# A change to a kernel

A Trainium2 kernel in raw Bass. Each change is traced through the code before it is run; then its result is given, and at the end why.

## The inputs

From the reference program:

~~~python
kernel_name = 'mk_xattn_ffn_d2_seqx_r8_82fae3'
~~~

The reference program's inputs, by name, type and shape:

~~~text
x: float32 [64, 128, 128]
ctx_1024: float32 [64, 120, 128]
L0_xattn_W: float32 [128, 128]
L0_xattn_b: float32 [128]
L0_ffn_gate_w: float32 [128, 8]
L0_ffn_sh_gate: float32 [128, 256]
L0_ffn_sh_up: float32 [128, 256]
L0_ffn_sh_down: float32 [256, 128]
L0_ffn_rt_gate: float32 [8, 128, 256]
L0_ffn_rt_up: float32 [8, 128, 256]
L0_ffn_rt_down: float32 [8, 256, 128]
L1_xattn_Wq: float32 [128, 128]
L1_xattn_bq: float32 [128]
L1_xattn_Wk: float32 [128, 128]
L1_xattn_bk: float32 [128]
L1_xattn_Wv: float32 [128, 128]
L1_xattn_bv: float32 [128]
L1_ffn_W_in: float32 [2040, 128]
L1_ffn_b_in: float32 [2040]
L1_ffn_W_out: float32 [128, 2040]
~~~

## The kernel

This version passes the check below. Parts that the changes do not touch are left out, as marked.

~~~python
from contextlib import ExitStack
import numpy as np
import concourse.bass as bass
from concourse import mybir
F32 = mybir.dt.float32
F32R = mybir.dt.float32r
BF16 = mybir.dt.bfloat16
I32 = mybir.dt.int32
ALU = mybir.AluOpType
ACT = mybir.ActivationFunctionType
AX = mybir.AxisListType
P = 128
B = 64
KEYS = 120
G = 4
NG = B // G
W = G * P
KW = G * KEYS
XB = 4
E = 8
FI = 256
FC = FI // P
HALVES = 2
HGS = (8, 8)
G0 = (0, 8)
HG = HGS[0]
HBS = tuple(G * n for n in HGS)
B0 = tuple(G * n for n in G0)
HTILES = tuple(n + E for n in HBS)
HRS = tuple(n // G for n in HTILES)
R0 = (0, HRS[0])
NR = sum(HRS)
HR = HRS[0]
MB, MT = HBS[0], HTILES[0]
QUADS = ((0, 4), (4, 4), (8, 4), (12, 4))
TREES = 8
DEPTH = 7
BIG = float(2.0 ** 40)
EPS = 1e-5
SCALE = float(P) ** -0.5
# ... lines 41 to 55 left out
    before = np.triu(np.ones((P, P), np.float32), 1) - 1.0
    rank = np.broadcast_to(np.arange(E, 0, -1, dtype=np.float32), (P, E))
    tile = np.broadcast_to(np.arange(MT, dtype=np.float32), (P, MT))
    pack = np.broadcast_to(float(E) ** (np.arange(MT, dtype=np.float32) % G), (P, MT))
# ... lines 60 to 64 left out
C_ID, C_IN, C_LV, C_BEF = 0, P, 2 * P, 3 * P
C_RANK = 4 * P
C_TILE = C_RANK + E
C_PACK = C_TILE + MT
C_KEEP = C_PACK + MT
C_END = C_KEEP + E * B
def program(nc, x, ctx_kv, ctx_t, w0, b0, gate, sh_gate, sh_up, sh_down, rt_gate, rt_up, rt_down,
            wq_t, bq, wk_t, bk, wv, bv, w_in, b_in, w_out, const, out):
    x_sorted = [nc.dram_tensor(f"x_sorted{h}", (HTILES[h] * P, P), F32, kind="Internal").ap() for h in range(HALVES)]
    y_sorted = [nc.dram_tensor(f"y_sorted{h}", ((HTILES[h] - 1) * P, P), F32, kind="Internal").ap() for h in range(HALVES)]
    rows2 = nc.dram_tensor("rows2", (B, P, P), F32, kind="Internal").ap()
    with ExitStack() as ctx:
        def sb(name, shape, dt=F32):
            return ctx.enter_context(nc.sbuf_tensor(name, shape, dt))
        def sem(name):
            return ctx.enter_context(nc.semaphore(name))
        def sems(name, n):
            return [sem(f"{name}{i}") for i in range(n)]
        X = sb("X", [P, B * P])
        KT = sb("KT", [P, B * KEYS])
        V = sb("V", [KEYS, B * P])
        WA = sb("WA", [P, C_RANK])
# ... lines 87 to 89 left out
        before = sb("before", [P, P], BF16)
        all_ones = sb("all_ones", [P, P], BF16)
        W0 = sb("W0", [P, P])
        WQT = sb("WQT", [P, P])
        WKT = sb("WKT", [P, P])
        WQC = sb("WQC", [P, P])
        WM = sb("WM", [P, P])
        WV = sb("WV", [P, P])
        GATE = sb("GATE", [P, E])
        W0C = sb("W0C", [P, P])
        SGU = sb("SGU", [P, 2 * FI])
        SD = sb("SD", [P, FC * P])
# ... lines 102 to 113 left out
        SCORE = sb("SCORE", [P, B])
        POS = sb("POS", [P, B], I32)
        EXPERTS = sb("EXPERTS", [P, NR], I32)
        LG = sb("LG", [P, MB * E])
# ... lines 118 to 125 left out
        PS = ctx.enter_context(nc.psum_tensor("PS", [P, 8 * 512], F32))
        TREE_W, EXPERT_W = 4 * 2 * TREES * P, E * 2 * FI + E * FC * P
        WORK = TREE_W + EXPERT_W
        ARENA = WORK + 10728
        arena_base = -(-nc.sbuf_base // 32) * 32
        ctx.enter_context(nc.sbuf_tensor("arena", [P, ARENA + 8], F32))
        class Cut:
            def __init__(self, start, end):
                self.at, self.end = start, end
            def take(self, name, n, parts=P, dt=F32):
                size = n if dt != BF16 else n // 2
                t = nc.alloc_sbuf_tensor_at(name, [parts, n], dt, offset=arena_base + 4 * self.at)
                self.at += -(-size // 8) * 8
                assert self.at <= self.end, name
                return t[:, :]
            def two(self, name, n, parts=P, dt=F32):
                return [self.take(f"{name}{i}", n, parts, dt) for i in range(2)]
        def bank(i, n=512, parts=P):
            return PS[0:parts, 512 * i:512 * i + n]
        IDENT = WA[:, C_ID:C_ID + P]
        COUNTS_IN = ((bank(3, HBS[0] * E), bank(0, HBS[0] * E)),
                     (bank(7, HBS[1] * E), bank(7, 2 * HBS[1] * E)[:, HBS[1] * E:]))
        NODES = 2 * TREES * P
# ... lines 149 to 162 left out
        WGU = cut.take("WGU", E * 2 * FI)
        WD = cut.take("WD", E * FC * P)
# ... lines 165 to 175 left out
        LGT = cut.take("LGT", W)
# ... lines 177 to 224 left out
        cast_done, zero_done, zeroed, half_done, ones_done, tree_hi, tree_split = (
            sem(n) for n in ("cast_done", "zero_done", "zeroed", "half_done", "ones_done", "tree_hi", "tree_split"))
# ... lines 227 to 236 left out
        top_done, route_step, r_oh, r_cnt, r_read, scored, placed, routed, dve_passed, pool_passed = (
            sem(n) for n in ("top_done", "route_step", "r_oh", "r_cnt", "r_read", "scored", "placed", "routed",
                             "dve_passed", "pool_passed"))
        k_act, k_scaled, k_in, scattered = sem("k_act"), sem("k_scaled"), sems("k_in", XB), sems("scattered", XB)
# ... lines 241 to 254 left out
        def cols(a, start, n):
            return a[:, start:start + n] if isinstance(start, int) else a[:, bass.ds(start, n)]
        def tile(a, j, n=P):
            return a[:, j * n:(j + 1) * n]
        def by_tile(a, n=P):
            return a.rearrange("p (t n) -> p t n", n=n)
        def slots(tensors, r, h, n=G):
            return tensors[h][bass.ds((r - R0[h]) * W, n * P), :].rearrange("(t p) d -> p t d", p=P)
        def et(a):
            return a.rearrange("p (e t) -> p e t", e=E)
        def rows_of(k):
            return late_rows[k - HG - XB] if k >= HG + XB else xs[k % XB]
        def all_scattered(eng, units):
            for v in range(XB):
                eng.wait_ge(scattered[v], 16 * G * len(range(v, units, XB)))
        def experts_of(eng, r):
            word = eng.value_load(cols(EXPERTS, r, 1)[0:1, :], min_val=0, max_val=E ** G - 1)
            return [(word // E ** t) % E for t in range(G)]
        def first(g):
            return isinstance(g, int) and g == 0
        def below(g, n):
            return isinstance(g, int) and g < n
        def last(g, n):
            return isinstance(g, int) and g >= NG - n
        def near_end(r):
            return isinstance(r, int) and r >= NR - 2
        def pair_tiles(r, v):
            return 1 if v and isinstance(r, int) and r in (HR - 1, NR - 1) else 2
        def unit_tiles(r):
            return 2 + pair_tiles(r, 1)
        DVE_TREE = 1
        ROUTES = {HG - 1: "choose0", HG: "choose0", HG + 2: "choose1", HG + 3: "count", NG + 1: "pack", NG + 2: "all"}
        SCATTER_FROM = HG + 4
        CALLS = [0, 6, 12, 18, 24, 30, 32]
        SCALED_IN = {HG + 4: (1, 2), HG + 5: (3,), HG + 6: (4, 5), HG + 7: (6,), HG + 8: (7,)}
        def phase_a(body):
            def stage(n):
                return n if 0 <= n < NG else None
            for f in range(NG + 3):
                k = f - SCATTER_FROM
                body(stage(f), stage(f - 1), stage(f - 2), stage(f - 3), f % 2,
                     range(CALLS[k], CALLS[k + 1]) if 0 <= k < len(CALLS) - 1 else (), ROUTES.get(f),
                     SCALED_IN.get(f, ()))
        def turned_by_act(g):
            return HG + 1 <= g <= HG + 2
        def quad_of(m):
            return [q for q, (start, n) in enumerate(QUADS) if start <= m < start + n][0]
        def ends_quad(m):
            return m is not None and m + 1 in [start + n for start, n in QUADS]
        def half_of(q):
            return 0 if QUADS[q][0] < HG else 1
        V_POOL = HG + 4
        FIRST_EARLY = HR + 2
        def c_bank(h, n, b):
            return 7 if below(h, n) else b
        def phase_c(eng, body):
            body(0, 0, None)
            with eng.Fori(0, NG // 2 - 2) as i:
                body(2 * i + 1, 1, i)
                body(2 * i + 2, 0, i)
            for g in range(NG - 3, NG):
                body(g, g % 2, (g - 1) // 2)
        FIRST_W = [(b0c[:, :], b0.rearrange("(p a) -> p a", a=1)), (W0[:, :], w0),
                   (WA[:, C_ID:C_IN], const[:, C_ID:C_IN])]
        ATT_W = [(WQT[:, :], wq_t), (WKT[:, :], wk_t), (bqc[:, :], bq.rearrange("(p a) -> p a", a=1)),
                 (bkc[:, :], bk.rearrange("(p a) -> p a", a=1)), (WV[:, :], wv),
                 (bvr[:, :], bv.partition_broadcast(KEYS))]
        LATE_W = [(SGU[:, 0:FI], sh_gate), (SGU[:, FI:], sh_up),
# ... lines 323 to 325 left out
        def _(sp):
# ... lines 327 to 329 left out
            def load_group(g, u):
                sp.dma_start(by_tile(cols(X, g * W, W)),
                             x[bass.ds(g * G, G), :, :].rearrange("b s d -> s b d")).then_inc(x_in[u], 16)
                sp.dma_start(by_tile(ctxT[u], KEYS),
                             ctx_t[bass.ds(g * G, G), :, :].rearrange("b d s -> d b s")).then_inc(ct_in[u], 16)
            def load_context(g, u):
                sp.dma_start(by_tile(ctx_rows[u]),
                             ctx_kv[bass.ds(g * G, G), :, :].rearrange("b s d -> s b d")).then_inc(c_in[u], 16)
            load_group(0, 0)
            sp.wait_ge(w_att, 16 * len(ATT_W))
            load_group(1, 1)
            for g in range(2):
# ... lines 342 to 347 left out
            def zero_slots(h, start):
                n = HTILES[h] // 2
                sp.dma_start(x_sorted[h][start * P:(start + n) * P, :].rearrange("(t p) d -> p t d", p=P),
                             zeros.unsqueeze(1).to_broadcast([P, n, P])).then_inc(zeroed, 16)
            def load_later(g):
                if g == 4:
# ... lines 354 to 370 left out
            def load_rows(k):
                v, i = k % XB, k // XB
                if k >= HG + XB:
                    sp.wait_ge(a_g_ps, NG)
                elif i:
                    sp.wait_ge(scattered[v], 16 * G * i)
                sp.wait_ge(a_rows, 16 * (k + 1))
                sp.dma_start(by_tile(rows_of(k)), rows2[k * G:(k + 1) * G, :, :].rearrange("b s d -> s b d")
                             ).then_inc(late_in[v] if k >= HG + XB else k_in[v], 16)
            def a_body(g):
                if g < NG - 2:
                    sp.wait_ge(a_pv_ps, g + 1)
                    load_context(g + 2, g % 2)
                if g < NG - 3:
                    sp.wait_ge(a_k1_ps, g + 2)
                    load_group(g + 3, (g + 1) % 2)
                sp.wait_ge(a_xn2, g + 1)
                sp.dma_start(rows2[g * G:(g + 1) * G, :, :].rearrange("b s d -> s b d"),
                             by_tile(xn2)).then_inc(a_rows, 16)
# ... lines 390 to 406 left out
            def r_load(r, u, h):
                sp.dma_start(by_tile(xs_in[u]),
                             slots(x_sorted, r, h)).then_inc(r_in[u], 16)
            def r_next(r, u, h):
                sp.wait_ge(r_xT_ps, r + 1)
                r_load(r + 2, u, h)
# ... lines 413 to 430 left out
            sp.wait_ge(a_rows, 16 * NG)
            sp.wait_ge(zeroed, 16 * 4)
        @block.gpsimd
        def _(pool):
# ... lines 435 to 439 left out
            def rstd(s, g, mv_done, ve_done, rs_done):
                pool.wait_ge(mv_done, g + 1)
                pool.tensor_tensor(ve[:, s, :], mv[:, s, :, 1], eps[:, :], ALU.add).then_inc(ve_done, 1)
                pool.wait_ge(ve_done, g + 1)
                pool.tensor_tensor(rs[:, s, :], ve[:, s, :], neg_half[:, :], ALU.pow).then_inc(rs_done, 1)
            def scale(k):
                v = k % XB
                rows = by_tile(rows_of(k))
                if k >= HG + XB:
                    pool.wait_ge(late_in[v], 16)
                else:
                    pool.wait_ge(k_in[v], 16 * (k // XB + 1))
                pool.tensor_tensor(rows, rows,
                                   SCORE[:, k * G:(k + 1) * G].unsqueeze(2).to_broadcast([P, G, P]),
                                   ALU.mult).then_inc(k_scaled, 1)
            def scatter(t, h, end):
                k = t // G
                v = k % XB
                if h and t % G == 2 and k + 2 < end:
                    scale(k + 2)
                if 0 < k < HG:
                    pool.wait_ge(k_act, k)
                else:
                    pool.wait_ge(k_scaled, k - HG + 2 if h else 1)
                pool.sem_inc(pool_passed, 1)
                pool.indirect_dma_start(x_sorted[h], bass.IndirectOffsetOnAxis(ap=POS[:, t:t + 1], axis=0),
                                        tile(rows_of(k), t % G), None).then_inc(scattered[v], 16)
            def a_body(f, g, l, m, u, calls=(), route=None, rows=()):
                if f is not None:
                    rstd(0, f, a_mv1, a_ve1, a_rs1)
                if calls and calls[0] == 0:
                    pool.wait_ge(zeroed, 16 * 4)
                    pool.wait_ge(placed, 1)
                half = (len(calls) + 1) // 2
                for t in calls[:half]:
                    scatter(t, 0, HG)
                if g is not None and g < V_POOL:
                    pool.wait_ge(a_v, g + 1)
                    row = by_tile(cols(V, g * W, W))
                    pool.tensor_tensor(row, row, bvr[:, :].unsqueeze(1).to_broadcast([KEYS, G, P]),
                                       ALU.add).then_inc(a_vb, 1)
                if g is not None:
                    rstd(1, g, a_mv2, a_ve2, a_rs2)
                for t in calls[half:]:
                    scatter(t, 0, HG)
                if route == "count":
                    pool.wait_ge(scored, 1)
                    scale(0)
            phase_a(a_body)
            pool.wait_ge(scored, 2)
            scale(HG)
            scale(HG + 1)
            pool.wait_ge(placed, 2)
            for t in range(B0[1], B):
                scatter(t, 1, NG)
            def gather(h, u, half):
                pool.tensor_copy(idx[:, u, :], cols(POS, h * G, G)).then_inc(c_idx, 1)
                pool.wait_ge(c_idx, h + 1)
                pool.sem_inc(pool_passed, 1)
                for j in range(G):
                    pool.indirect_dma_start(tile(ys[u], j), None, y_sorted[half],
                                            bass.IndirectOffsetOnAxis(ap=idx[:, u, j:j + 1], axis=0)
                                            ).then_inc(y_in[u], 16)
            all_scattered(pool, NG)
            for u in range(2):
                pool.wait_ge(r_out[u], 16 * (len(range(u, HR, 2)) + 1))
            gather(0, 0, 0)
            gather(1, 1, 0)
# ... lines 508 to 511 left out
            for u in range(2):
                pool.wait_ge(r_out[u], 16 * (NR // 2 + 1))
            def c_body(g, u, half):
                if not last(g, 2):
                    rstd(0, g + 2, c_mv3, c_ve3, c_rs3)
                    if not last(g, 3):
                        gather(g + 3, 1 - u, half)
                if not last(g, 1):
                    rstd(1, g + 1, c_mv4, c_ve4, c_rs4)
            c_body(0, 0, 0)
            with pool.Fori(0, HG // 2 - 2) as i:
                c_body(2 * i + 1, 1, 0)
                c_body(2 * i + 2, 0, 0)
            with pool.Fori(HG // 2 - 2, NG // 2 - 2) as i:
                c_body(2 * i + 1, 1, 1)
                c_body(2 * i + 2, 0, 1)
# ... lines 528 to 530 left out
        def _(act):
            for weights, done in ((FIRST_W, w_id), (ATT_W, w_att)):
                for dst, src in weights:
                    act.dma_start(dst, src).then_inc(done, 16)
            def r_evac_x(r, u):
                act.wait_ge(r_xT_ps, r + 1)
                act.activation(xsT[u], bank(0), ACT.Copy).then_inc(r_xT, 1)
            def score(h):
                act.wait_ge(top_done, (2, 4)[h])
                act.activation(SCORE[:, B0[h]:B0[h] + HBS[h]], top[:, 0:HBS[h]], ACT.Sigmoid).then_inc(scored, 1)
            def scale(k):
                v = k % XB
                act.wait_ge(k_in[v], 16 * (k // XB + 1))
                for j in range(G):
                    i = act.activation(tile(xs[v], j), tile(xs[v], j), ACT.Identity,
                                       scale=SCORE[:, k * G + j:k * G + j + 1])
                i.then_inc(k_act, 1)
            def evac_keys(f):
                act.wait_ge(a_k1_ps, f + 1)
                if first(f):
                    act.wait_ge(m_done, 1)
                act.activation(cols(KT, f * KW, KW), bank(0, KW), ACT.Identity, bias=bmc[:, :]).then_inc(a_k1, 1)
            def a_body(f, g, l, m, u, calls=(), route=None, rows=()):
                if m is not None:
                    q = quad_of(m)
                    at = (m - QUADS[q][0]) * 32
                    act.wait_ge(a_g_ps, m + 1)
                    if q and at == 0:
                        act.wait_ge(a_lgT_ps, q)
                    act.activation(LGT[at:at + 32, :], bank(2, W, 32), ACT.Copy).then_inc(a_gT, 1)
                if g is not None:
                    act.wait_ge(a_max, g + 1)
                    if not first(g):
                        act.wait_ge(a_pT_ps, g)
                        act.wait_ge(a_x1, g)
                    for j in range(G):
                        i = act.activation(tile(prob, j, KEYS), tile(bank(1, KW), j, KEYS), ACT.Exp,
                                           bias=nmax[:, j:j + 1], accum_out=ssum[:, j:j + 1])
                    i.then_inc(a_exp, 1)
                if first(g):
                    evac_keys(0)
                if l is not None:
                    act.wait_ge(a_x2T_ps, l + 1)
                    if not first(l):
                        act.wait_ge(a_g_ps, l)
                    act.activation(xn2T_h, bank(2), ACT.Copy).then_inc(a_x2h, 1)
                if f is not None:
                    act.wait_ge(a_k0_ps, f + 1)
                    act.activation(K0T, bank(0, KW), ACT.Copy).then_inc(a_k0, 1)
                    if g is not None and turned_by_act(g):
                        act.wait_ge(a_pT_ps, g + 1)
                        act.activation(probT, bank(1, W, KEYS), ACT.Copy).then_inc(a_pT, 1)
                    if route == "count":
                        act.wait_ge(r_cnt, 1)
                        act.activation(et(counts), by_tile(COUNTS_IN[0][1], E).rearrange("p t e -> p e t"), ACT.Copy)
                        act.activation(ahead, COUNTS_IN[0][0], ACT.Copy).then_inc(r_read, 1)
                        score(0)
                for k in rows:
                    scale(k)
                if f is not None:
                    act.wait_ge(a_xnT_ps, f + 1)
                    act.activation(xnT, bank(2), ACT.Identity, bias=1.0).then_inc(a_xnT, 1)
                if l is not None:
                    act.wait_ge(s_gu_ps, l + 1)
                    if not first(l):
                        act.wait_ge(s_y_ps, l)
                    act.activation(s_act, PS[:, 4 * 512:6 * 512], ACT.Silu).then_inc(s_sil, 1)
                if f is not None and f < V_POOL:
                    act.wait_ge(a_v_ps, f + 1)
                    act.activation(cols(V, f * W, W), bank(3, W, KEYS), ACT.Copy).then_inc(a_v, 1)
                if f is not None and not first(f):
                    evac_keys(f)
                if route == "all":
                    score(1)
                    r_evac_x(0, 0)
            phase_a(a_body)
            def c_xnT_evac(h):
                act.wait_ge(c_xnT_ps, h + 1)
                if not first(h):
                    act.wait_ge(c_s_ps, h)
                act.activation(xn3T, bank(c_bank(h, 2, 5)), ACT.Identity, bias=1.0).then_inc(c_xnT, 1)
            def c_softmax(h):
                act.wait_ge(c_shift, h + 1)
                act.activation(prob1, prob1, ACT.Exp, scale=SCALE).then_inc(c_exp, 1)
            def c_pT_evac(h):
                act.wait_ge(c_pT_ps, h + 1)
                if not first(h):
                    act.wait_ge(c_pv_ps, h)
                act.activation(prob1T, bank(c_bank(h, 1, 5), W, KEYS), ACT.Copy).then_inc(c_pT, 1)
            def c_x4_high(h):
                act.wait_ge(c_x4T_ps, h + 1)
                act.activation(x4T_h, bank(7), ACT.Copy).then_inc(c_x4h, 1)
            def r_silu(r, v):
                n = pair_tiles(r, v)
                act.wait_ge(r_gu_ps, 2 * r + v + 1)
                pair = by_tile(PS[:, 512 * (1 + 2 * v):512 * (1 + 2 * v + n)], 512)
                act.activation(by_tile(sg[v][:, 0:n * FI], FI), pair[:, :, 0:FI], ACT.Silu).then_inc(r_sg, 1)
            def r_evac_y(r, u, stores, h):
                act.wait_ge(r_y_ps, 2 * r + 2)
                act.wait_ge(r_out[u], 16 * (stores + 1))
                n = unit_tiles(r)
                act.activation(yo[u][:, 0:n * P], bank(6, n * P), ACT.Copy).then_inc(r_y, 1)
                act.wait_ge(r_y, r + 1)
                act.dma_start(slots(y_sorted, r, h, n),
                              by_tile(yo[u][:, 0:n * P])).then_inc(r_out[u], 16)
            def r_body(r, u, stores):
# ... lines 637 to 669 left out
            def t_acc_evac(g):
                act.wait_ge(t_out, 2 * TREES * (g + 1))
                if not first(g):
                    act.wait_ge(t_acc, g)
                act.activation(accT, bank(4), ACT.Copy).then_inc(t_accT, 1)
# ... lines 675 to 692 left out
        def _(pe):
            def turn(dst, src, rows, n, signal):
                for j in range(G):
                    i = pe.transpose(dst[0:n, j * rows:(j + 1) * rows], tile(src, j, n), IDENT[0:rows, 0:rows])
                i.then_inc(signal, 1)
            def r_turn(r, u):
                pe.wait_ge(r_in[u], 16 * (r // 2 + 1))
                turn(bank(0), xs_in[u], P, P, r_xT_ps)
            def r_gate_up(q, v, r, u):
                pe.wait_ge(r_xT, r + 1)
                pe.wait_ge(r_w, q + 1)
                if not below(q, 2):
                    pe.wait_ge(r_act, q - 1)
                for t in range(pair_tiles(r, v)):
                    for n in range(2 * FC):
                        i = pe.matmul(tile(bank(1 + 2 * v + t), n), tile(w_now[v], 2 * FC * t + n),
                                      tile(xsT[u], 2 * v + t), start=True, stop=True)
                i.then_inc(r_gu_ps, 1)
            def s_down(start, n=2):
                for j in range(start, start + n):
                    for c in range(FC):
                        i = pe.matmul(tile(bank(3), j), s_act[:, c * W + j * P:c * W + (j + 1) * P],
                                      SD[:, c * P:(c + 1) * P], start=(c == 0), stop=(c == FC - 1))
                return i
            def a_count(h):
                if h == 0:
                    pe.wait_ge(cast_done, 1)
                    pe.wait_ge(ones_done, 1)
                    pe.wait_ge(s_add, HG + 1)
                pe.wait_ge(r_oh, h + 1)
                some = onehot_b[:, 0:HBS[h] * E]
                pe.matmul(COUNTS_IN[h][0], before[:, :], some, start=True, stop=True)
                if h:
                    pe.matmul(et(COUNTS_IN[h][1]), all_ones[:, :], some.rearrange("p (t e) -> p e t", e=E),
                              start=True, stop=True).then_inc(r_cnt, 1)
                else:
                    pe.matmul(COUNTS_IN[h][1], all_ones[:, :], some, start=True, stop=True).then_inc(r_cnt, 1)
            def merge_weights():
                pe.wait_ge(m_step, 4)
                pe.matmul(bank(4, P), WKT[:, :], WQC[:, :], start=True, stop=True)
                pe.matmul(PS[:, 512 * 5:512 * 5 + 1], WQC[:, :], bkc[:, :], start=True, stop=True).then_inc(m_ps, 1)
            def project_keys(f, u):
                pe.wait_ge(ct_in[u], 16 * (f // 2 + 1))
                if first(f):
                    pe.wait_ge(w0_step, 4)
                else:
                    pe.wait_ge(a_k1, f)
                pe.matmul(bank(0, KW), W0C[:, :], ctxT[u], start=True, stop=True).then_inc(a_k0_ps, 1)
            def a_body(f, g, l, m, u, calls=(), route=None, rows=()):
                if g is not None:
                    pe.wait_ge(a_xnT, g + 1)
                    pe.wait_ge(a_k0, g + 1)
                    if not first(g):
                        pe.wait_ge(a_x1, g)
                    for j in range(G):
                        i = pe.matmul(tile(bank(1, KW), j, KEYS), tile(xnT, j), tile(K0T, j, KEYS),
                                      start=True, stop=True)
                    i.then_inc(a_s_ps, 1)
                if first(g):
                    merge_weights()
                    pe.wait_ge(m_done, 1)
                    pe.matmul(bank(0, KW), WM[:, :], ctxT[0], start=True, stop=True).then_inc(a_k1_ps, 1)
                elif f is not None:
                    project_keys(f, u)
                if route == "all":
                    pe.wait_ge(a_gT, NG)
                    turn(bank(5), LGT, P, P, a_lgT_ps)
# ... lines 760 to 763 left out
                if l is not None:
# ... lines 765 to 768 left out
                    turn(bank(2), xn2, P, P, a_x2T_ps)
                if route == "all":
                    s_down(2, 1)
                    a_count(1)
# ... lines 773 to 775 left out
                elif m is not None:
                    s_down(2).then_inc(s_y_ps, 1)
                if route == "all":
                    pe.wait_ge(w_exp, 48)
                    pe.wait_ge(routed, 1)
# ... lines 781 to 807 left out
                if f is not None:
                    pe.wait_ge(a_xn, f + 1)
                    if first(f):
                        pe.wait_ge(w_id, 16 * len(FIRST_W))
                    else:
                        pe.wait_ge(a_xnT, f)
# ... lines 814 to 826 left out
                if f is not None:
# ... lines 828 to 831 left out
                    if first(f):
                        pe.wait_ge(w_att, 16 * len(ATT_W))
                    for j in range(G):
                        i = pe.matmul(tile(bank(3, W, KEYS), j), tile(ctxT[u], j, KEYS), WV[:, :],
# ... lines 836 to 842 left out
                if l is not None:
                    if first(l):
                        pe.wait_ge(gate_done, 1)
                    pe.wait_ge(a_xnT, f + 1 if f is not None else NG)
                    pe.matmul(bank(2), GATE_hl, xn2T_h, start=True, stop=False)
                    pe.matmul(bank(2), GATE_hl, xn2T_l, start=False, stop=True).then_inc(a_g_ps, 1)
            first_experts = []
            phase_a(a_body)
            def c_turn_x(h):
                pe.wait_ge(c_xn3, h + 1)
                if below(h, 2) and h:
                    pe.wait_ge(c_x4l, h)
                turn(bank(c_bank(h, 2, 5)), xn_c, P, P, c_xnT_ps)
            def c_scores(h):
                pe.wait_ge(c_xnT, h + 1)
                for j in range(G):
                    i = pe.matmul(tile(bank(7, KW), j, KEYS), tile(xn3T, j), cols(KT, h * KW + j * KEYS, KEYS),
                                  start=True, stop=True)
                i.then_inc(c_s_ps, 1)
            def c_turn_prob(h):
                pe.wait_ge(c_exp, h + 1)
                turn(bank(c_bank(h, 1, 5), W, KEYS), prob1, P, KEYS, c_pT_ps)
            def c_values(h):
                pe.wait_ge(c_pT, h + 1)
                if first(h):
                    pe.wait_ge(a_vb, V_POOL)
                if not below(h, 2):
                    pe.wait_ge(t_res, h - 1)
                for j in range(G):
                    i = pe.matmul(tile(bank(c_bank(h, 1, 6)), j), tile(prob1T, j), cols(V, h * W + j * P, P),
                                  start=True, stop=True)
                i.then_inc(c_pv_ps, 1)
            def c_turn_x4(h):
                pe.wait_ge(c_xn4, h + 1)
                turn(bank(7), xn_c, P, P, c_x4T_ps)
            pe.wait_ge(s_add, NG)
            pe.wait_ge(a_rows, 16 * NG)
            def r_down(r, v, experts):
                pe.wait_ge(r_act, 2 * r + v + 1)
                for t in range(pair_tiles(r, v)):
                    for c in range(FC):
                        i = pe.matmul(tile(bank(6), 2 * v + t), tile(ract[v], FC * t + c),
                                      cols(WD, experts[2 * v + t] * (FC * P) + c * P, P), start=(c == 0), stop=(c == FC - 1))
                i.then_inc(r_y_ps, 1)
# ... lines 887 to 938 left out
            def t_path(g, p):
                pe.wait_ge(t_dec, TREES * g + p + 1)
                pe.matmul(bank(2 * (p % 2)), anc_in[:, :], dec[p % 2], start=False, stop=True,
                          skip_group_check=True).then_inc(t_mask, 1)
                pe.matmul(bank(2 * (p % 2) + 1), anc_lv[:, :], dec[p % 2], start=False, stop=True,
                          skip_group_check=True).then_inc(t_mask, 1)
            def t_output(g, p):
                q = TREES * g + p
                if p == 0 and not first(g):
                    pe.wait_ge(t_accT, g)
                for c in range(2):
                    pe.wait_ge(t_lo, 2 * q + c + 1)
                    hi, lo = tile(wout_h, 2 * p + c), tile(wout_l, 2 * p + c)
                    act_h, act_l = tile(sil_h[p % 2], c, W), tile(sil_l[p % 2], c, W)
                    pe.matmul(bank(4), lo, act_h, start=(p == 0 and c == 0), stop=False)
                    pe.matmul(bank(4), hi, act_l, start=False, stop=False)
                    pe.matmul(bank(4), hi, act_h, start=False,
                              stop=(p == TREES - 1 and c == 1)).then_inc(t_out, 1)
            def c_body(g, u, stores):
                for p in range(TREES):
# ... lines 959 to 991 left out
        def _(dve):
            def stats(s, g, st_done, mv_done):
                dve.sem_inc(dve_passed, 1)
                for j in range(G):
                    i = dve.bn_stats(st[:, s, j, :], cols(X, g * W + j * P, P))
                i.then_inc(st_done, 1)
                dve.wait_ge(st_done, g + 1)
                dve.sem_inc(dve_passed, 1)
                for j in range(G):
                    i = dve.bn_aggr(mv[:, s, j, :], st[:, s, j, :])
                i.then_inc(mv_done, 1)
            def normalise(s, g, rs_done, dst, done):
                dve.wait_ge(rs_done, g + 1)
                for j in range(G):
                    i = dve.tensor_scalar(tile(dst, j), cols(X, g * W + j * P, P), mv[:, s, j, 0:1],
                                          rs[:, s, j:j + 1], ALU.subtract, ALU.mult)
                i.then_inc(done, 1)
            def cast_constants():
                dve.wait_ge(w_late, 16 * len(LATE_W))
                dve.tensor_copy(anc_in[:, :], WA[:, C_IN:C_IN + P])
                dve.tensor_copy(anc_lv[:, :], WA[:, C_LV:C_LV + P])
                dve.tensor_copy(before[:, :], WA[:, C_BEF:C_BEF + P]).then_inc(cast_done, 1)
            def split_trees_high():
                dve.wait_ge(w_tree, 32)
                dve.tensor_copy(win_h, win_f)
                dve.tensor_copy(wout_h, wout_f).then_inc(tree_hi, 1)
            def split_trees_low(lo, f32, hi):
                dve.wait_ge(tree_hi, 1)
                dve.tensor_tensor(lo, f32, hi.bitcast(F32), ALU.subtract).then_inc(tree_split, 1)
            def split_shared():
                dve.wait_ge(w_late, 16 * len(LATE_W))
                dve.tensor_copy(SGU_h, SGU[:, :]).then_inc(s_w_hi, 1)
                dve.wait_ge(s_w_hi, 1)
                dve.tensor_tensor(SGU_l, SGU[:, :], SGU_h.bitcast(F32), ALU.subtract).then_inc(s_w, 1)
            def centre(weights, step_done, k, w, b, bd, dst):
                dve.wait_ge(weights, 16 * len(FIRST_W if k else ATT_W))
                dve.tensor_scalar(bd[:, :], b[:, :], 1.0 / P, None, ALU.mult).then_inc(step_done, 1)
                dve.bn_stats(wst[:, k, :], w[:, :]).then_inc(step_done, 1)
                dve.wait_ge(step_done, 2)
                dve.bn_aggr(wmv[:, k, :], wst[:, k, :]).then_inc(step_done, 1)
                dve.wait_ge(step_done, 3)
                dve.tensor_scalar(dst[:, :], w[:, :], wmv[:, k, 0:1], bd[:, 0:1], ALU.subtract, ALU.add).then_inc(step_done, 1)
            def split_gate():
                dve.wait_ge(w_late, 16 * len(LATE_W))
                dve.wait_ge(zero_done, 1)
                dve.tensor_copy(GATE_hl, zeros).then_inc(gate_step, 1)
                dve.wait_ge(gate_step, 1)
                dve.tensor_copy(GATE_hl[:, 0:E], GATE[:, :]).then_inc(gate_step, 1)
                dve.wait_ge(gate_step, 2)
                dve.tensor_tensor(GATE_hl[:, E:2 * E], GATE[:, :], GATE_hl[:, 0:E].bitcast(F32),
                                  ALU.subtract).then_inc(gate_done, 1)
            def take_logits(m, b):
                q = quad_of(m)
                n = QUADS[q][1]
                dve.wait_ge(a_lgT_ps, q + 1)
                src = bank(b).rearrange("p (j k x) -> p j k x", j=G, k=G)
                start = (QUADS[q][0] - G0[half_of(q)]) * G * E
                dst = LG[:, start:start + n * G * E].rearrange("p (k j e) -> p j k e", k=n, j=G)
                dve.tensor_copy(dst, src[:, :, 0:n, 0:E]).then_inc(lg_step, 1)
                dve.wait_ge(lg_step, q + 1)
                dve.tensor_tensor(dst, dst, src[:, :, 0:n, E:2 * E], ALU.add).then_inc(a_lg, 1)
            def r_weights(r, v, experts):
                if not below(r, 1):
                    dve.wait_ge(r_gu_ps, 2 * r + v - 1)
                for t in range(pair_tiles(r, v)):
                    i = dve.tensor_copy(tile(w_now[v], t, 2 * FI),
                                        cols(WGU, experts[2 * v + t] * (2 * FI), 2 * FI))
                i.then_inc(r_w, 1)
            def take_merged():
                dve.wait_ge(m_ps, 1)
                dve.tensor_copy(WM[:, :], bank(4, P))
                dve.tensor_copy(bmc[:, :], PS[:, 512 * 5:512 * 5 + 1]).then_inc(m_done, 1)
            def add_shared(m):
                if m is not None:
                    dve.wait_ge(s_y_ps, m + 1)
                    row = cols(X, m * W, W)
                    dve.tensor_tensor(row, row, bank(3), ALU.add).then_inc(s_add, 1)
            def a_body(f, g, l, m, u, calls=(), route=None, rows=()):
                if g is not None:
                    dve.wait_ge(a_s_ps, g + 1)
                    dve.tensor_reduce(nmax[:, :], by_tile(bank(1, KW), KEYS), AX.X, ALU.max,
                                      negate=True).then_inc(a_max, 1)
                if first(g):
                    take_merged()
                if l is not None:
                    if not first(l):
                        dve.wait_ge(a_x2T_ps, l)
                        dve.wait_ge(a_rows, 16 * l)
                    normalise(1, l, a_rs2, xn2, a_xn2)
                if f is not None:
                    dve.wait_ge(x_in[u], 16 * (f // 2 + 1))
                    stats(0, f, a_st1, a_mv1)
                if route == "all":
                    take_logits(m, 5)
                    a_choose(3)
# ... lines 1087 to 1090 left out
                    r_weights(0, 1, now)
                if route == "pack":
                    a_choose(2)
                else:
                    add_shared(m)
                if g is not None:
# ... lines 1097 to 1102 left out
                    dve.wait_ge(a_x2h, l + 1)
                    dve.tensor_tensor(xn2T_l, bank(2), xn2T_h.bitcast(F32), ALU.subtract).then_inc(a_x2l, 1)
                if first(f):
                    centre(w_id, w0_step, 1, W0, b0c, b0d, W0C)
                if f is not None:
                    if not first(f):
                        dve.wait_ge(a_xnT_ps, f)
                    normalise(0, f, a_rs1, xn, a_xn)
                if first(f):
                    centre(w_att, m_step, 0, WQT, bqc, bqd, WQC)
                if f is not None and ends_quad(m):
                    take_logits(m, 0)
                if g is not None:
                    dve.wait_ge(a_rec, g + 1)
                    dve.wait_ge(a_pv_ps, g + 1)
                    for j in range(G):
                        row = cols(X, g * W + j * P, P)
                        i = dve.scalar_tensor_tensor(out=row, in0=tile(bank(1), j), scalar=srec[:, j:j + 1],
                                                     in1=row, op0=ALU.mult, op1=ALU.add)
                    i.then_inc(a_x1, 1)
                    dve.wait_ge(a_x1, g + 1)
                    stats(1, g, a_st2, a_mv2)
                if f is not None and f >= V_POOL:
                    dve.wait_ge(a_v_ps, f + 1)
                    dve.tensor_tensor(by_tile(cols(V, f * W, W)), by_tile(bank(3, W, KEYS)),
                                      bvr[:, :].unsqueeze(1).to_broadcast([KEYS, G, P]), ALU.add).then_inc(a_v, 1)
                if route == "count":
                    dve.wait_ge(r_read, 1)
                    a_first_slots(0)
                if route == "pack":
                    add_shared(m)
                    a_pack(0)
                if l is not None:
                    dve.wait_ge(s_sil, l + 1)
                    dve.tensor_tensor(s_act, s_act, PS[:, 6 * 512:8 * 512], ALU.mult).then_inc(s_act_d, 1)
                if route == "choose0":
                    choose_tops(0) if f == HG - 1 else choose_experts(0)
                if route == "choose1":
                    a_choose(1)
                if route == "count":
                    a_slots(0)
                if first(g):
                    cast_constants()
                    split_shared()
                    split_gate()
            steps = [0]
            def step(ins):
                steps[0] += 1
                ins.then_inc(route_step, 1)
                dve.wait_ge(route_step, steps[0])
            def te(a):
                return a.rearrange("p (t e) -> p t e", e=E)
            def over_e(a, n):
                return a.unsqueeze(2).to_broadcast([P, n, E])
            rank = c_rout[:, 0:E]
            tile_no = c_rout[:, E:E + MT]
            pack = c_rout[:, C_PACK - C_RANK:C_KEEP - C_RANK]
            keeps = [c_rout[:, C_KEEP - C_RANK + E * B0[h]:C_KEEP - C_RANK + E * (B0[h] + HBS[h])] for h in range(HALVES)]
            def quad_cols(q):
                start, n = (QUADS[q][0] - G0[half_of(q)]) * G, QUADS[q][1] * G
                return (n, *(a[:, start * E:(start + n) * E] for a in (LG[:, :], lead, onehot, onehot_b)),
                        top[:, start:start + n], best[:, start:start + n])
            def choose_tops(q):
                n, lg, ld, oh, oh_b, tp, bs = quad_cols(q)
                if q == 0:
                    dve.wait_ge(w_late, 16 * len(LATE_W))
                if q == 2:
                    dve.wait_ge(scored, 1)
                dve.wait_ge(a_lg, q + 1)
                dve.tensor_reduce(tp, te(lg), AX.X, ALU.max).then_inc(top_done, 1)
                dve.wait_ge(top_done, q + 1)
                step(dve.tensor_tensor(te(ld), te(lg), over_e(tp, n), ALU.is_ge))
                step(dve.tensor_tensor(te(ld), te(ld), rank.unsqueeze(1).to_broadcast([P, n, E]), ALU.mult))
            def choose_experts(q):
                n, lg, ld, oh, oh_b, tp, bs = quad_cols(q)
                step(dve.tensor_reduce(bs, te(ld), AX.X, ALU.max))
                step(dve.tensor_tensor(te(oh), te(ld), over_e(bs, n), ALU.is_equal))
                i = dve.tensor_copy(oh_b, oh)
                if QUADS[q][0] + QUADS[q][1] in (HG, NG):
                    i.then_inc(r_oh, 1)
            def a_choose(q):
                choose_tops(q)
                choose_experts(q)
            def a_first_slots(h):
# ... lines 1187 to 1198 left out
                step(dve.tensor_scalar(first_slot, first_slot, float(P), None, ALU.mult))
            def a_slots(h):
                n = HBS[h]
                up, sl, ld, oh = (a[:, 0:n * E] for a in (upto, slot, lead, onehot))
                ah = COUNTS_IN[1][0] if h else ahead
                step(dve.tensor_tensor(et(sl), et(up), first_slot.unsqueeze(2).to_broadcast([P, E, n]), ALU.add))
                step(dve.tensor_tensor(te(ld), te(ah), sl.rearrange("p (e t) -> p t e", e=E), ALU.add))
                step(dve.tensor_tensor(ld, ld, oh, ALU.mult))
                step(dve.tensor_reduce(posf[:, 0:n], te(ld), AX.X, ALU.add))
                dve.tensor_copy(POS[:, B0[h]:B0[h] + n], posf[:, 0:n]).then_inc(placed, 1)
            def a_pack(h):
                n = HTILES[h]
                ps, ex = passed[:, 0:n * E], expert_f[:, 0:n]
                step(dve.tensor_tensor(te(ps), over_e(tile_no[:, 0:n], n),
                                       tile_end.unsqueeze(1).to_broadcast([P, n, E]), ALU.is_ge))
                step(dve.tensor_reduce(ex, te(ps), AX.X, ALU.add))
                step(dve.tensor_scalar(ex, ex, float(E - 1), None, ALU.min))
                step(dve.tensor_tensor(ex, ex, pack[:, 0:n], ALU.mult))
                step(dve.tensor_reduce(packed[:, 0:HRS[h]], by_tile(ex, G), AX.X, ALU.add))
                dve.tensor_copy(EXPERTS[:, R0[h]:R0[h] + HRS[h]], packed[:, 0:HRS[h]]).then_inc(routed, 1)
            phase_a(a_body)
            def c_add_routed(h, u):
                dve.wait_ge(y_in[u], 16 * G * (h // 2 + 1))
                row = cols(X, h * W, W)
                dve.tensor_tensor(row, row, ys[u], ALU.add).then_inc(c_x2, 1)
            def c_stats3(h):
                dve.wait_ge(c_x2, h + 1)
                stats(0, h, c_st3, c_mv3)
            def c_norm3(h):
                if not first(h):
                    dve.wait_ge(c_x4T_ps, 1 if below(h, 2) else h - 1)
                normalise(0, h, c_rs3, xn_c, c_xn3)
            def c_max_scores(h):
                dve.wait_ge(c_s_ps, h + 1)
                dve.tensor_reduce(nmax[:, :], by_tile(bank(7, KW), KEYS), AX.X, ALU.max, negate=True).then_inc(c_max, 1)
                dve.wait_ge(c_max, h + 1)
                if not first(h):
                    dve.wait_ge(c_pT_ps, h)
                dve.tensor_tensor(by_tile(prob1, KEYS), by_tile(bank(7, KW), KEYS),
                                  nmax[:, :].unsqueeze(2).to_broadcast([P, G, KEYS]), ALU.add).then_inc(c_shift, 1)
            def c_sums(h):
                dve.wait_ge(c_exp, h + 1)
                dve.tensor_reduce(ssum[:, :], by_tile(prob1, KEYS), AX.X, ALU.add).then_inc(c_sum, 1)
                dve.wait_ge(c_sum, h + 1)
                dve.reciprocal(srec[:, :], ssum[:, :]).then_inc(c_rec, 1)
            def c_attended(h):
                dve.wait_ge(c_rec, h + 1)
                dve.wait_ge(c_pv_ps, h + 1)
                for j in range(G):
                    row = cols(X, h * W + j * P, P)
                    i = dve.scalar_tensor_tensor(out=row, in0=tile(bank(c_bank(h, 1, 6)), j), scalar=srec[:, j:j + 1],
                                                 in1=row, op0=ALU.mult, op1=ALU.add)
                i.then_inc(c_x3, 1)
            def c_stats4(h):
                dve.wait_ge(c_x3, h + 1)
                stats(1, h, c_st4, c_mv4)
            def c_norm4(h):
                dve.wait_ge(c_xnT_ps, 1 if first(h) else NG if last(h, 1) else h + 2)
                normalise(1, h, c_rs4, xn_c, c_xn4)
            def c_x4_low(h):
                dve.wait_ge(c_x4h, h + 1)
                dve.tensor_tensor(x4T_l, bank(7), x4T_h.bitcast(F32), ALU.subtract).then_inc(c_x4l, 1)
            def r_mul(r, v):
                n = pair_tiles(r, v)
                dve.wait_ge(r_sg, 2 * r + v + 1)
                if not below(r, 1):
                    dve.wait_ge(r_y_ps, 2 * r + v - 1)
                pair = by_tile(PS[:, 512 * (1 + 2 * v):512 * (1 + 2 * v + n)], 512)
                dve.tensor_tensor(by_tile(ract[v][:, 0:n * FI], FI), by_tile(sg[v][:, 0:n * FI], FI), pair[:, :, FI:],
                                  ALU.mult).then_inc(r_act, 1)
            def c_rows3(h):
                c_add_routed(h, h)
                c_stats3(h)
            def c_rows4(h):
                c_sums(h)
                c_attended(h)
                c_stats4(h)
            def r_first(r):
                coming = experts_of(dve, r + 1)
                r_weights(r + 1, 0, coming)
                r_mul(r, 0)
                return coming
            def r_second(r, coming):
                r_weights(r + 1, 1, coming)
                r_mul(r, 1)
# ... lines 1284 to 1315 left out
            def t_decide(g, p):
                q = TREES * g + p
                dve.wait_ge(t_in, q + 1)
                if not below(q, 2):
                    dve.wait_ge(t_mask, 2 * q - 2)
                dve.tensor_scalar(dec[p % 2], bank(2 * (p % 2)), b_in_c[:, 2 * p:2 * p + 1], 0.0,
                                  ALU.add, ALU.is_gt).then_inc(t_dec, 1)
# ... lines 1323 to 1337 left out
            def t_result(g, u, stores):
                dve.wait_ge(t_acc, g + 1)
                dve.wait_ge(stored[u], 16 * (stores + 1))
                dve.tensor_tensor(res[u], cols(X, g * W, W), bank(6), ALU.add).then_inc(t_res, 1)
# ... lines 1342 to 1376 left out
_OUT = (B, P, P)
def kernel(**inputs):
# ... lines 1379 to 1382 left out
    def by_chunk(w, last):
        w = w.reshape(TREES, nodes, -1)
        pad = np.full((TREES, 1, w.shape[2]), last, w.dtype)
        return np.concatenate([w[:, :P - 1], pad, w[:, P - 1:]], 1).reshape(TREES * 2 * P, -1)
# ... lines 1387 to 1401 left out
    args = [nc.dram_tensor(f"in_{k}", v.shape, mybir.dt.from_np(v.dtype), kind="ExternalInput").ap()
            for k, v in arrays.items()]
    out = nc.dram_tensor("out_0", _OUT, F32, kind="ExternalOutput").ap()
# ... lines 1405 to 1408 left out
~~~

## The check

Each version is built for the chip and then run in the instruction-level simulator with its race detector on. The run must end, and the outputs must be finite and agree with the reference within bounds. A version can fail by a data race, a semaphore race, a deadlock, NaN or inf, wrong values, a read of memory that it has not written, or a refusal by the build. The simulator fills memory that was never written with NaN and refuses most reads of bytes that still belong to an earlier tile.

## Change 1, to the kernel above

~~~diff
--- before.py
+++ after.py
@@ -283,17 +283,18 @@
         def unit_tiles(r):
             return 2 + pair_tiles(r, 1)
         DVE_TREE = 1
-        ROUTES = {HG - 1: "choose0", HG: "choose0", HG + 2: "choose1", HG + 3: "count", NG + 1: "pack", NG + 2: "all"}
+        ROUTES = {HG - 1: "choose0", HG: "choose0", HG + 2: "choose1", HG + 3: "count", HG + 4: "slots",
+                  NG + 1: "pack", NG + 2: "all"}
         SCATTER_FROM = HG + 4
-        CALLS = [0, 6, 12, 18, 24, 30, 32]
-        SCALED_IN = {HG + 4: (1, 2), HG + 5: (3,), HG + 6: (4, 5), HG + 7: (6,), HG + 8: (7,)}
+        CALLS = [(0, 0, 3), (3, 7, 10), (10, 14, 17), (17, 20, 23), (23, 26, 29), (29, 32, 32)]
+        SCALED_IN = {HG + 4: (1,), HG + 5: (2, 3), HG + 6: (4,), HG + 7: (5, 6), HG + 8: (7,)}
         def phase_a(body):
             def stage(n):
                 return n if 0 <= n < NG else None
             for f in range(NG + 3):
                 k = f - SCATTER_FROM
                 body(stage(f), stage(f - 1), stage(f - 2), stage(f - 3), f % 2,
-                     range(CALLS[k], CALLS[k + 1]) if 0 <= k < len(CALLS) - 1 else (), ROUTES.get(f),
+                     CALLS[k] if 0 <= k < len(CALLS) else (0, 0, 0), ROUTES.get(f),
                      SCALED_IN.get(f, ()))
         def turned_by_act(g):
             return HG + 1 <= g <= HG + 2
@@ -464,14 +465,10 @@
                 pool.sem_inc(pool_passed, 1)
                 pool.indirect_dma_start(x_sorted[h], bass.IndirectOffsetOnAxis(ap=POS[:, t:t + 1], axis=0),
                                         tile(rows_of(k), t % G), None).then_inc(scattered[v], 16)
-            def a_body(f, g, l, m, u, calls=(), route=None, rows=()):
+            def a_body(f, g, l, m, u, calls=(0, 0, 0), route=None, rows=()):
                 if f is not None:
                     rstd(0, f, a_mv1, a_ve1, a_rs1)
-                if calls and calls[0] == 0:
-                    pool.wait_ge(zeroed, 16 * 4)
-                    pool.wait_ge(placed, 1)
-                half = (len(calls) + 1) // 2
-                for t in calls[:half]:
+                for t in range(calls[0], calls[1]):
                     scatter(t, 0, HG)
                 if g is not None and g < V_POOL:
                     pool.wait_ge(a_v, g + 1)
@@ -480,11 +477,13 @@
                                        ALU.add).then_inc(a_vb, 1)
                 if g is not None:
                     rstd(1, g, a_mv2, a_ve2, a_rs2)
-                for t in calls[half:]:
-                    scatter(t, 0, HG)
-                if route == "count":
+                if route == "slots":
                     pool.wait_ge(scored, 1)
                     scale(0)
+                    pool.wait_ge(zeroed, 16 * 4)
+                    pool.wait_ge(placed, 1)
+                for t in range(calls[1], calls[2]):
+                    scatter(t, 0, HG)
             phase_a(a_body)
             pool.wait_ge(scored, 2)
             scale(HG)
@@ -550,7 +549,7 @@
                 if first(f):
                     act.wait_ge(m_done, 1)
                 act.activation(cols(KT, f * KW, KW), bank(0, KW), ACT.Identity, bias=bmc[:, :]).then_inc(a_k1, 1)
-            def a_body(f, g, l, m, u, calls=(), route=None, rows=()):
+            def a_body(f, g, l, m, u, calls=(0, 0, 0), route=None, rows=()):
                 if m is not None:
                     q = quad_of(m)
                     at = (m - QUADS[q][0]) * 32
@@ -584,6 +583,7 @@
                         act.wait_ge(r_cnt, 1)
                         act.activation(et(counts), by_tile(COUNTS_IN[0][1], E).rearrange("p t e -> p e t"), ACT.Copy)
                         act.activation(ahead, COUNTS_IN[0][0], ACT.Copy).then_inc(r_read, 1)
+                    if route == "slots":
                         score(0)
                 for k in rows:
                     scale(k)
@@ -738,7 +738,7 @@
                 else:
                     pe.wait_ge(a_k1, f)
                 pe.matmul(bank(0, KW), W0C[:, :], ctxT[u], start=True, stop=True).then_inc(a_k0_ps, 1)
-            def a_body(f, g, l, m, u, calls=(), route=None, rows=()):
+            def a_body(f, g, l, m, u, calls=(0, 0, 0), route=None, rows=()):
                 if g is not None:
                     pe.wait_ge(a_xnT, g + 1)
                     pe.wait_ge(a_k0, g + 1)
@@ -1066,7 +1066,7 @@
                     dve.wait_ge(s_y_ps, m + 1)
                     row = cols(X, m * W, W)
                     dve.tensor_tensor(row, row, bank(3), ALU.add).then_inc(s_add, 1)
-            def a_body(f, g, l, m, u, calls=(), route=None, rows=()):
+            def a_body(f, g, l, m, u, calls=(0, 0, 0), route=None, rows=()):
                 if g is not None:
                     dve.wait_ge(a_s_ps, g + 1)
                     dve.tensor_reduce(nmax[:, :], by_tile(bank(1, KW), KEYS), AX.X, ALU.max,
@@ -1112,6 +1112,8 @@
                     centre(w_att, m_step, 0, WQT, bqc, bqd, WQC)
                 if f is not None and ends_quad(m):
                     take_logits(m, 0)
+                if route == "slots":
+                    a_slots(0)
                 if g is not None:
                     dve.wait_ge(a_rec, g + 1)
                     dve.wait_ge(a_pv_ps, g + 1)
@@ -1139,8 +1141,6 @@
                     choose_tops(0) if f == HG - 1 else choose_experts(0)
                 if route == "choose1":
                     a_choose(1)
-                if route == "count":
-                    a_slots(0)
                 if first(g):
                     cast_constants()
                     split_shared()
~~~

### Trace

1. The diff, hunk by hunk, with HG = 8, NG = 16, G = 4, XB = 4.
- Hunk 1: ROUTES gains `HG + 4: "slots"` (f = 12). CALLS becomes six triples for f = 12..17. SCALED_IN becomes {12:(1,), 13:(2,3), 14:(4,), 15:(5,6), 16:(7,)}.
- Hunks 2 and 3 (Pool a_body): the scatters run over `range(calls[0], calls[1])` and `range(calls[1], calls[2])`. The waits on `scored`, `zeroed` and `placed`, and `scale(0)`, move to f = 12, after `rstd(1, g, ...)`.
- Hunks 4, 6 and 7: default argument only.
- Hunk 5 (ACT): `score(0)` moves from f = 11 to f = 12. It reads `top`, writes SCORE[:, 0:32] and increments `scored`.
- Hunks 8 and 9 (DVE): `a_slots(0)` moves from the end of body 11 to the middle of body 12. It touches upto, slot, first_slot, lead, onehot, ahead, posf, POS, `route_step` and `placed`.

2. Coverage of the scatters. First and second parts per body: f=12: none, 0-2; f=13: 3-6, 7-9; f=14: 10-13, 14-16; f=15: 17-19, 20-22; f=16: 23-25, 26-28; f=17: 29-31, none. All 32 appear once and in order, so the `scattered[v]` totals stay as they were. In body 12, `wait_ge(zeroed, 16 * 4)` and `wait_ge(placed, 1)` stand before scatter 0. The scaled units are 1..7 in order, so `k_act` = k still means that unit k is scaled.

3. The move of `a_slots(0)` on DVE. Between the old and new place lie, in body 12, nmax, normalise, stats and add_shared. Does `take_logits` come between? m = 9, and `ends_quad(9)` needs 10 in [4, 8, 12, 16], so it does not. No `step` falls in between, so the `route_step` numbering is unchanged. `a_first_slots(0)` in body 11 still comes first and ends with a `step` wait; `ahead` is covered by `dve.wait_ge(r_read, 1)` in body 11. The next write of lead and onehot is `a_choose(2)` at f = 17, behind the `step` waits of `a_slots`.

4. `placed` against Pool. DVE body 12 before `a_slots` needs `a_rs2` ≥ 11 (Pool body 11) and `a_rs1` ≥ 13 (first line of Pool body 12). Pool's `rstd(1, 11)` waits for `a_mv2` ≥ 12, which DVE gives after `a_slots` in its body 12. So `placed` is raised before Pool reaches its wait, without a cycle.

5. The move of `score(0)`. It waits `top_done` ≥ 2, met by `a_choose(1)` at f = 10. Can `top` be overwritten first? `choose_tops(2)` has `dve.wait_ge(scored, 1)`, and `a_choose(3)` follows it. Pool's `scale(0)` has `pool.wait_ge(scored, 1)` directly before it. `score(1)` comes at f = 18, so the count 1 means `score(0)`.

6. The new neighbour on ACT. Body 12 has f = 12, g = 11. `turned_by_act(11)` is false (it holds for 9 and 10). The stream is: K0T copy, `score(0)`, then `for k in rows: scale(k)` with rows = (1,). `scale(1)` is `act.wait_ge(k_in[v], 16 * (k // XB + 1))`, that is `k_in[1]` ≥ 16, followed by four activations with `scale=SCORE[:, k * G + j:k * G + j + 1]`, columns 4..7. Those columns lie inside SCORE[:, 0:32], which the instruction immediately before writes.

7. What orders that read after the write? ACT never waits on `scored`. The only wait in between is `k_in[1]`, raised by `load_rows(1)` on SP. The printed waits of `load_rows(1)` (v = 1, i = 0) are only `a_rows` ≥ 32, the store of rows2 for group 1, far earlier than the score. Its call site is left out and is not guessed at. SP's printed waits in a_body are `a_pv_ps`, `a_k1_ps` and `a_xn2`. For one of them to carry `score(0)` of body 12, `load_rows(1)` would have to come after a signal raised behind ACT's mid-body 12. The diff does not touch SP, and in the passing version `scale(1)` sat at this same point of body 12, after the K0T copy, waiting for the same load. So the load cannot depend on anything ACT issues later than `scale(1)`. What remains is a dependence on `scored` itself, and no printed SP line has it.

8. What ordered it before the change? `score(0)` stood in body 11, and ACT body 12 has waits that depend on ACT's later instructions of body 11. `act.wait_ge(a_max, 12)` needs DVE's nmax, which waits `a_s_ps` ≥ 12. That needs PE's `pe.wait_ge(a_xnT, g + 1)` = 12, and `a_xnT` reaches 12 by the xnT activation of body 11, issued after `score(0)`. That chain stood between write and read; now all of those waits come before the write. The Trainium skill, "VectorE: DVE Perf Modes", states that a same-engine read-after-write without a semaphore is unsafe, and that a per-partition scalar operand was read stale, including a ScalarE result used as the next op's `scale`. This is a data race on SCORE[:, 4:8], ACT write against ACT read, present in the instruction stream on every schedule.

9. Remaining: a deadlock through `k_act`. Scatter t waits `k_act` ≥ t // 4.
- Pool body 13, first part (3-6) needs unit 1, from ACT body 12.
- Body 13, second part (7-9) needs unit 2, from ACT body 13.
- Body 14 (10-13) needs unit 3, from body 13; (14-16) needs unit 4, from body 14.
- Body 15 (17-19) needs unit 4; (20-22) needs unit 5.
- Body 16 (23-25) needs unit 6, from body 15; (26-28) needs unit 7, from body 16.

10. Buffer reuse in that chain. `scale(4)` waits `k_in[0]` ≥ 32; `load_rows(4)` waits `scattered[0]` ≥ 64, scatters 0-3, issued by the start of Pool body 13. Unit 5 needs scatters 4-7 (body 13), unit 6 needs 8-11 (first part of body 14) and is scaled in ACT body 15, unit 7 needs 12-15 (second part of body 14) and is scaled in ACT body 16. Each producer lies at least one body earlier, so the printed lines give no cycle. The SP positions of these loads are left out.

11. The PE a_body takes `calls` and shows no use of it in the printed lines; the new route name "slots" matches none of its printed tests. No shape, bank or allocation changes, so the build has nothing new to refuse.

12. Weighing. The moves of `a_slots(0)` and of Pool's `scale(0)` keep their waits, and no cycle shows. The one fault is the read of SCORE[:, 4:8] by `scale(1)` directly behind `score(0)` on ACT in body 12, with only a DMA wait that does not derive from the score. The forecast is a data race on SCORE.

Verdict before the run: it fails with a data race (chance of passing: 14 in 100).

### Result

The version failed with a data race.

~~~text
RaceCondition: Single-core race (core 0)
READ(SCORE) without proper synchronization with prior op WRITE(SCORE) which is Activation instruction #142, but this READ is only synchronized with Activation instructions through #135.
Prior Instruction I-1422 : ACT Activation wait:S[top_done]>=2 out=[dt.float32@SCORE_set:[[64, 128], [1, 32]]] in=[dt.float32@top_89_set:[[32, 128], [1, 32]], 0, 1, 0] func=ActivationFunctionType.Sigmoid  update:S[scored]++1
Current Instruction I-1424 : ACT Activation wait:S[k_in1]>=16 out=[dt.float32@xsa1_61_set:[[512, 128], [1, 128]]] in=[dt.float32@xsa1_61_set:[[512, 128], [1, 128]], 0, dt.float32@SCORE_set+4:[[64, 128], [1, 1]], 0] func=ActivationFunctionType.Identity 
~~~

## Trying a fix

Steps 6 to 8 found it: Activation #142 is `score(0)`, and I-1424 on `k_in1` is `scale(1)` reading `SCORE_set+4`, synchronized only through #135. The moved `score(0)` set it off. ACT must wait for `scored` after it; one wait there covers every later `scale(k)`.

~~~diff
--- before.py
+++ after.py
@@ -586,4 +586,5 @@
                     if route == "slots":
                         score(0)
+                        act.wait_ge(scored, 1)
                 for k in rows:
                     scale(k)
~~~

The wait puts the completed write of SCORE before all of ACT's scales. It cannot block: `score(0)` precedes it and needs only `top_done` from body 10. The other increment of `scored`, `score(1)` at f = 18, follows the wait on ACT, so the count is safe. Pool already waits for its reads. The remaining risk is a cycle through the later scatters and the left-out places of `load_rows`; a pass is more likely than not. Chance of passing: 80 in 100.

The patched version passed the check.

The pass confirms that a wait on `scored` after `score(0)` closes the reported pair, and with it the doubt about a cycle is settled in the simulator; the patched version was not run on a chip. The patch cures the fault: `scored` rises on the writing Sigmoid itself. It gives up only the overlap of that Sigmoid with the ACT instructions right behind it; every part of the change stays.

## Why change 1 failed

The rule, from the race message: a read needs a wait or an explicit drain that covers the write, on the same engine too. Before the change, body 12's `a_max` wait stood between the two and covered the score through PE and DVE.

A chip may be at risk too (not run): the Trainium skill, "VectorE: DVE Perf Modes", reports a ScalarE accumulator output read stale as the next op's `scale`. Here the operand is the ordinary output of an activation, so the risk is inferred from that case.

The trace in hindsight. The forecast was right. Steps 6 and 8 decide the case and hold. Step 7 left room for the unprinted call site of `load_rows(1)` to carry the score; the message shows that it does not. Step 3's list of what lies between the two places of `a_slots(0)` is incomplete: the subtract into `xn2T_l` and the left-out lines 1097 to 1102 lie there too, so its "No `step` falls in between" rests partly on lines that are not printed. The race does not turn on this. Steps 7 and 10 left SP lines open.

To carry over. When a change moves a write later or a read earlier on its engine, check each later reader on that same engine, per-partition `scale` operands included, for a wait or an explicit drain between the two that covers the write, for instance a wait on the producer's semaphore or through a chain over other engines. The old order may have come from an indirect cross-engine chain that now lies before the write.
